# A change to a kernel

A Trainium2 kernel in Tile for eight cores. Each change is traced through the code before it is run; then its result is given, and at the end why.

## The inputs

From the reference program:

~~~python
kernel_name = 'mk_adaln_ffn_d1_seqx_r8_6dcb56'
~~~

The reference program's inputs, by name, type and shape, before any split over the cores:

~~~text
x: bfloat16 [16, 128, 256]
cond_2048: bfloat16 [16, 256]
L0_cond_ada_w: bfloat16 [256, 1536]
L0_cond_ada_b: bfloat16 [1536]
L0_cond_qkv_w: bfloat16 [256, 6144]
L0_cond_qkv_b: bfloat16 [6144]
L0_cond_out_w: bfloat16 [2048, 256]
L0_cond_out_b: bfloat16 [256]
L0_cond_ffn_w1: bfloat16 [256, 1024]
L0_cond_ffn_b1: bfloat16 [1024]
L0_cond_ffn_w2: bfloat16 [1024, 256]
L0_cond_ffn_b2: bfloat16 [256]
L0_ffn_router_w: bfloat16 [16, 256]
L0_ffn_w_gate: bfloat16 [16, 256, 176]
L0_ffn_w_up: bfloat16 [16, 256, 176]
L0_ffn_w_down: bfloat16 [16, 176, 256]
L0_ffn_sh_gate: bfloat16 [256, 704]
L0_ffn_sh_up: bfloat16 [256, 704]
L0_ffn_sh_down: bfloat16 [704, 256]
L0_ffn_sh_gate_w: bfloat16 [256, 1]
~~~

## The kernel

This version passes the check below.

~~~python
from concourse import mybir
from concourse.masks import make_identity
F32 = mybir.dt.float32
BF = mybir.dt.bfloat16
ACT = mybir.ActivationFunctionType
ALU = mybir.AluOpType
AX = mybir.AxisListType
B8 = ("core_a", "core_b", "hbm")
def input_shard_spec():
    return {"x": (B8, None, None), "cond_2048": (B8, None)}
def kernel(tc, ins, outs):
    nc = tc.nc
    out = outs[0]
    mult, add, sub = ALU.mult, ALU.add, ALU.subtract
    SC = 128 ** -0.5
    with (
        tc.sbuf_pool(name="cst", bufs=1) as cst,
        tc.sbuf_pool(name="wk", bufs=2) as wk,
        tc.psum_pool(name="ps", bufs=2) as ps,
    ):
        junk = cst.tile([128, 256], BF, name="junk")
        nc.vector.memset(junk[:], 0.25)
        ident = cst.tile([128, 128], BF, name="ident")
        make_identity(nc, ident[:])
        ones = cst.tile([1, 128], BF, name="ones")
        nc.gpsimd.memset(ones[:], 1.0)
        mhalf = cst.tile([128, 2], F32, name="mhalf")
        nc.gpsimd.memset(mhalf[:], -0.5)
        def load(shape, src, name, eng=nc.sync):
            t = cst.tile(shape, BF, name=name)
            eng.dma_start(out=t[:], in_=src)
            return t
        def row(src):
            return src.rearrange("(o f) -> o f", o=1)
        aw = ins["L0_cond_ada_w"].rearrange("(p k) n -> p k n", k=2)
        qw = ins["L0_cond_qkv_w"].rearrange("(p k) n -> p k n", k=2)
        ow = ins["L0_cond_out_w"].rearrange("(h p) f -> p h f", p=128)
        qkvw = [[None] * 3 for _ in range(4)]
        def load_qkv(g, j):
            c = j * 2048 + g * 512
            qkvw[g][j] = load([128, 2, 512], qw[:, :, c:c + 512], f"qkvw{g}_{j}")
        x_sb = load([128, 2, 256], ins["x"].rearrange("b t f -> t b f"), "x_sb")
        rowsC2 = load([2, 256], ins["cond_2048"][:, :], "rowsC2", nc.scalar)
        rowsA = load([6, 256], ins["L0_cond_ada_b"].rearrange("(c f) -> c f", f=256), "rowsA", nc.scalar)
        rowsB = load([48, 128], ins["L0_cond_qkv_b"].rearrange("(c f) -> c f", f=128), "rowsB", nc.gpsimd)
        rowsF = load([8, 128], ins["L0_cond_ffn_b1"].rearrange("(c f) -> c f", f=128), "rowsF", nc.gpsimd)
        rowO = load([1, 256], row(ins["L0_cond_out_b"]), "rowO", nc.gpsimd)
        rowF2 = load([1, 256], row(ins["L0_cond_ffn_b2"]), "rowF2", nc.gpsimd)
        abv = ins["L0_cond_ada_b"].rearrange("(o a g f) -> o a g f", o=1, a=2, g=3)
        rowsE = load([1, 2, 256], abv[:, :, 2, :], "rowsE", nc.gpsimd)
        rowsR = load([16, 256], ins["L0_ffn_router_w"][:, :], "rowsR", nc.gpsimd)
        rowG = load([1, 256], ins["L0_ffn_sh_gate_w"].rearrange("f o -> o f"), "rowG", nc.gpsimd)
        adaw1 = load([128, 2, 512], aw[:, :, 0:512], "adaw1")
        for g in range(2):
            for j in range(3):
                load_qkv(g, j)
        outw = [load([128, 4, 256], ow[:, 0:4, :], "outw0")]
        load_qkv(2, 0)
        load_qkv(2, 1)
        outw.append(load([128, 4, 256], ow[:, 4:8, :], "outw1"))
        load_qkv(2, 2)
        load_qkv(3, 0)
        load_qkv(3, 1)
        adaw2 = load([128, 2, 1024], aw[:, :, 512:1536], "adaw2")
        load_qkv(3, 2)
        outw.append(load([128, 4, 256], ow[:, 8:12, :], "outw2"))
        outw.append(load([128, 4, 256], ow[:, 12:16, :], "outw3"))
        w1 = load([128, 2, 1024], ins["L0_cond_ffn_w1"].rearrange("(p k) n -> p k n", k=2), "w1")
        w2 = load([128, 8, 256], ins["L0_cond_ffn_w2"].rearrange("(m p) f -> p m f", p=128), "w2")
        shg = load([128, 2, 704], ins["L0_ffn_sh_gate"].rearrange("(p k) n -> p k n", k=2), "shg")
        shu = load([128, 2, 704], ins["L0_ffn_sh_up"].rearrange("(p k) n -> p k n", k=2), "shu")
        shd = load([128, 5, 256], ins["L0_ffn_sh_down"][0:640, :].rearrange("(m p) f -> p m f", p=128), "shd")
        shd2 = load([64, 256], ins["L0_ffn_sh_down"][640:704, :], "shd2")
        wgr = ins["L0_ffn_w_gate"].rearrange("e (p k) i -> p e k i", k=2)
        wur = ins["L0_ffn_w_up"].rearrange("e (p k) i -> p e k i", k=2)
        wg = [load([128, 16, 176], wgr[:, :, k, :], f"wg{k}") for k in range(2)]
        wu = [load([128, 16, 176], wur[:, :, k, :], f"wu{k}") for k in range(2)]
        wd = load([128, 22, 256], ins["L0_ffn_w_down"].rearrange("e (j m) f -> (e j) m f", m=22), "wd")
        def mm(out_, lhsT, rhs, start, stop):
            return nc.tensor.matmul(out_, lhsT=lhsT, rhs=rhs, start=start, stop=stop)
        def warm(n):
            for _ in range(n):
                pw = ps.tile([128, 256], F32, name="pw", tag="mm")
                mm(pw[:], junk[:, 0:128], junk[:], True, True)
        colA = cst.tile([128, 2, 2], BF, name="colA")
        abc = cst.tile([128, 2, 6], F32, name="abc")
        adac = [None] * 6
        def cond_cols():
            pA = ps.tile([128, 2, 2], BF, name="pA", tag="tp")
            for k in range(2):
                nc.tensor.transpose(pA[:, k, :], rowsC2[:, k::2], ident[0:2, 0:2])
            nc.vector.tensor_copy(colA[:], pA[:])
        def bias_cols():
            pA = ps.tile([128, 2, 6], BF, name="pA6", tag="tp")
            for k in range(2):
                nc.tensor.transpose(pA[:, k, :], rowsA[:, k::2], ident[0:6, 0:6])
            nc.vector.tensor_copy(abc[:], pA[:])
        def ada_cols(c, w, base):
            pc = ps.tile([128, 2, 2], F32, name="pc", tag="tp")
            for k in range(2):
                for kk in range(2):
                    mm(pc[:, k, :], w[:, kk, base + k:base + 256:2], colA[:, kk, :], kk == 0, kk == 1)
            t = cst.tile([128, 2, 2], F32, name=f"adac{c}")
            adac[c] = t
            nc.vector.scalar_tensor_tensor(
                out=t[:], in0=pc[:], scalar=1.0 if c in (1, 4) else 0.0,
                in1=abc[:, :, c:c + 1].to_broadcast([128, 2, 2]), op0=add, op1=add)
        def rstd(srcs, name):
            n = len(srcs)
            mv = cst.tile([128, n, 2], F32, name=f"mv{name}")
            rs = cst.tile([128, n], F32, name=f"rs{name}")
            ve = cst.tile([128, n], F32, name=f"ve{name}")
            sts = []
            for i, src in enumerate(srcs):
                st = wk.tile([128, 6], F32, name="st")
                nc.vector.bn_stats(out=st[:], in_=src)
                sts.append(st)
            for i, st in enumerate(sts):
                nc.vector.bn_aggr(out=mv[:, i, :], in_=st[:])
            nc.vector.tensor_scalar(out=ve[:], in0=mv[:, :, 1], scalar1=1e-6, scalar2=None, op0=add)
            nc.gpsimd.tensor_tensor(out=rs[:], in0=ve[:], in1=mhalf[:, 0:n], op=ALU.pow)
            return mv, rs
        def centre(src, mv, rs, i):
            xn = wk.tile([128, 256], BF, name="xn")
            nc.vector.tensor_scalar(out=xn[:], in0=src, scalar1=mv[:, i, 0:1], scalar2=rs[:, i:i + 1], op0=sub,
                                    op1=mult)
            return xn
        def turn(xn, dst, cs, csc, b):
            pt = ps.tile([128, 2, 128], BF, name="ptx", tag="tp")
            for k in range(2):
                nc.tensor.transpose(pt[:, k, :], xn[:, k::2], ident[:])
            nc.vector.tensor_scalar(
                out=dst[:, 0, b, :], in0=pt[:, 0, :], scalar1=adac[csc][:, 0, b:b + 1],
                scalar2=adac[cs][:, 0, b:b + 1], op0=mult, op1=add)
            nc.scalar.activation(dst[:, 1, b, :], pt[:, 1, :], ACT.Identity, bias=adac[cs][:, 1, b:b + 1],
                                 scale=adac[csc][:, 1, b:b + 1])
        x1T = cst.tile([128, 2, 2, 128], BF, name="x1T")
        colB = cst.tile([128, 56], F32, name="colB")
        sq = cst.tile([128, 16], F32, name="sq")
        def qkv_bias():
            pB = ps.tile([128, 56], BF, name="pB", tag="tp")
            nc.tensor.transpose(pB[:, 0:48], rowsB[:], ident[0:48, 0:48])
            nc.tensor.transpose(pB[:, 48:56], rowsF[:], ident[0:8, 0:8])
            nc.vector.tensor_scalar(out=sq[:], in0=pB[:, 0:16], scalar1=SC, scalar2=None, op0=mult)
            nc.vector.tensor_copy(colB[:], pB[:])
        acc = []
        def start_acc():
            for b in range(2):
                a = ps.tile([128, 256], F32, name=f"acc{b}", tag=f"acc{b}", bufs=1)
                mm(a[:], ones[:], rowO[:], True, False)
                acc.append(a)
        qT = [wk.tile([128, 4, 2, 128], BF, name="qT", bufs=4) for _ in range(4)]
        kT = [wk.tile([128, 4, 2, 128], BF, name="kT", bufs=4) for _ in range(4)]
        V = [[wk.tile([128, 512], BF, name="V", bufs=8) for _ in range(2)] for _ in range(4)]
        def qk(g, which, h2):
            w = qkvw[g][0 if which == "q" else 1]
            dst = (qT if which == "q" else kT)[g]
            pq = ps.tile([128, 2, 256], F32, name="pq", tag="mm")
            for i in range(2):
                for k in range(2):
                    c = (h2 + i) * 128
                    mm(pq[:, i, :], w[:, k, c:c + 128], x1T[:, k, :, :], k == 0, k == 1)
            if which == "q":
                for i in range(2):
                    h = g * 4 + h2 + i
                    nc.scalar.activation(dst[:, h2 + i, :, :].rearrange("p b t -> p (b t)"), pq[:, i, :],
                                         ACT.Identity, bias=sq[:, h:h + 1], scale=SC)
            else:
                h0 = 16 + g * 4 + h2
                nc.vector.tensor_tensor(
                    out=dst[:, h2:h2 + 2, :, :].rearrange("p h b t -> p h (b t)"), in0=pq[:],
                    in1=colB[:, h0:h0 + 2].unsqueeze(2).to_broadcast([128, 2, 256]), op=add)
        def evac(dst, src, on_act):
            if on_act:
                nc.scalar.copy(dst, src)
            else:
                nc.vector.tensor_copy(dst, src)
        def val(g, b, on_act=True):
            pv = ps.tile([128, 512], F32, name="pv", tag="mm")
            for k in range(2):
                mm(pv[:], x1T[:, k, b, :], qkvw[g][2][:, k, :], k == 0, k == 1)
            evac(V[g][b][:], pv[:], on_act)
        gates = cst.tile([128, 2, 2, 256], F32, name="gates")
        rwT = cst.tile([128, 2, 17], BF, name="rwT")
        class Unit:
            def __init__(self, g, b):
                self.g, self.b = g, b
            def S(self):
                self.s = ps.tile([128, 4, 128], F32, name="S", tag="s")
                for i in range(4):
                    mm(self.s[:, i, :], qT[self.g][:, i, self.b, :], kT[self.g][:, i, self.b, :], True, True)
                self.nm = wk.tile([128, 4], F32, name="nm", bufs=3)
                nc.vector.tensor_reduce(out=self.nm[:], in_=self.s[:], axis=AX.X, op=ALU.max, negate=True)
                self.p = wk.tile([128, 4, 128], BF, name="P", bufs=3)
                self.zs = wk.tile([128, 4], F32, name="zs", bufs=3)
            def X(self, i0, i1):
                for i in range(i0, i1):
                    nc.scalar.activation(self.p[:, i, :], self.s[:, i, :], ACT.Exp, bias=self.nm[:, i:i + 1],
                                         scale=1.0, accum_out=self.zs[:, i:i + 1])
            def N(self, on_dve=False):
                rz = wk.tile([128, 4], F32, name="rz", bufs=3)
                nc.vector.reciprocal(rz[:], self.zs[:])
                self.pn = wk.tile([128, 4, 128], BF, name="Pn", bufs=3)
                if on_dve:
                    for i in range(4):
                        nc.vector.tensor_scalar(out=self.pn[:, i, :], in0=self.p[:, i, :], scalar1=rz[:, i:i + 1],
                                                scalar2=None, op0=mult)
                else:
                    nc.gpsimd.tensor_tensor(out=self.pn[:], in0=self.p[:],
                                            in1=rz[:].unsqueeze(2).to_broadcast([128, 4, 128]), op=mult)
            def F(self):
                pt = ps.tile([128, 4, 128], BF, name="pt", tag="tp")
                for i in range(4):
                    nc.tensor.transpose(pt[:, i, :], self.pn[:, i, :], ident[:])
                self.pT = wk.tile([128, 4, 128], BF, name="PT", bufs=3)
                nc.vector.tensor_copy(self.pT[:], pt[:])
            def V(self):
                po = ps.tile([128, 4, 128], F32, name="po", tag="tp")
                for i in range(4):
                    mm(po[:, i, :], V[self.g][self.b][:, i * 128:(i + 1) * 128], self.pT[:, i, :], True, True)
                self.oT = wk.tile([128, 4, 128], BF, name="OT", bufs=3)
                nc.vector.tensor_tensor(
                    out=self.oT[:], in0=po[:],
                    in1=colB[:, 32 + self.g * 4:36 + self.g * 4].unsqueeze(2).to_broadcast([128, 4, 128]), op=add)
            def P(self):
                for i in range(4):
                    mm(acc[self.b][:], self.oT[:, i, :], outw[self.g][:, i, :], False, self.g == 3 and i == 3)
        def gate(gi):
            c = (0, 768)[gi]
            pg = ps.tile([128, 2, 256], F32, name="pg", tag="mm")
            for b in range(2):
                for kk in range(2):
                    mm(pg[:, b, :], colA[:, kk, b:b + 1].to_broadcast([128, 128]), adaw2[:, kk, c:c + 256],
                       kk == 0, False)
                mm(pg[:, b, :], ones[:], rowsE[:, gi, :], False, True)
            evac(gates[:, gi, :, :], pg[:], gi == 0)
        sel = cst.tile([16, 16, 8], BF, name="sel")
        def router_cols():
            nc.gpsimd.tensor_copy(sel[:], ident[0:16, 0:16].unsqueeze(2).to_broadcast([16, 16, 8]))
            pC = ps.tile([128, 2, 18], BF, name="pC", tag="tp")
            for k in range(2):
                nc.tensor.transpose(pC[:, k, 0:16], rowsR[:, k::2], ident[0:16, 0:16])
                nc.tensor.transpose(pC[:, k, 16:17], rowG[:, k::2], ident[0:1, 0:1])
            nc.vector.tensor_copy(rwT[:], pC[:, :, 0:17])
        x2T = cst.tile([128, 2, 2, 128], BF, name="x2T")
        hT = cst.tile([128, 2, 2, 128], BF, name="hT")
        xr = [cst.tile([128, 256], F32, name=f"xr{b}") for b in range(2)]
        xn2, h1T, acc2, hb = [None] * 2, [None] * 2, [None] * 2, [None] * 2
        Cb, sg, cT = [None] * 2, [None] * 2, [None] * 2
        sacc, f1 = [None] * 2, [None] * 2
        stat2 = [None] * 2
        def residual(b):
            t1 = wk.tile([128, 256], F32, name="t1")
            nc.vector.tensor_tensor(out=t1[:], in0=acc[b][:], in1=gates[:, 0, b, :], op=mult)
            nc.vector.tensor_tensor(out=xr[b][:], in0=t1[:], in1=x_sb[:, b, :], op=add)
            stat2[b] = rstd([xr[b][:]], f"2{b}")
        def centre2(b):
            xn2[b] = centre(xr[b][:], stat2[b][0], stat2[b][1], 0)
        def ffn1(b, mh):
            if mh == 0:
                h1T[b] = wk.tile([128, 8, 128], BF, name="h1T")
                acc2[b] = ps.tile([128, 256], F32, name="acc2", tag=f"acc{b}", bufs=1)
                mm(acc2[b][:], ones[:], rowF2[:], True, False)
            pf = ps.tile([128, 4, 128], F32, name="pf", tag="mm")
            for i in range(4):
                m = mh * 4 + i
                for k in range(2):
                    mm(pf[:, i, :], w1[:, k, m * 128:(m + 1) * 128], x2T[:, k, b, :], k == 0, k == 1)
            for i in range(4):
                m = mh * 4 + i
                nc.scalar.activation(h1T[b][:, m, :], pf[:, i, :], ACT.Gelu, bias=colB[:, 48 + m:49 + m])
        def ffn2(b, m0, m1):
            for m in range(m0, m1):
                mm(acc2[b][:], h1T[b][:, m, :], w2[:, m, :], False, m == 7)
        def hidden(b):
            t2 = wk.tile([128, 256], F32, name="t2")
            nc.vector.tensor_tensor(out=t2[:], in0=acc2[b][:], in1=gates[:, 1, b, :], op=mult)
            hb[b] = wk.tile([128, 256], BF, name="hb")
            nc.vector.tensor_tensor(out=hb[b][:], in0=t2[:], in1=xr[b][:], op=add)
        def hidden_T(b):
            ph = ps.tile([128, 2, 128], BF, name="ph", tag="tp")
            for k in range(2):
                nc.tensor.transpose(ph[:, k, :], hb[b][:, k::2], ident[:])
            nc.vector.tensor_copy(hT[:, :, b, :], ph[:])
        def router(b):
            pl = ps.tile([128, 17], F32, name="pl", tag="tp")
            for k in range(2):
                mm(pl[:], hT[:, k, b, :], rwT[:, k, :], k == 0, k == 1)
            lg = wk.tile([128, 17], F32, name="lg")
            nc.vector.tensor_copy(lg[:], pl[:])
            m8 = wk.tile([128, 8], F32, name="m8")
            nc.vector.max(out=m8[:], in_=lg[:, 0:16])
            nmx = wk.tile([128, 1], F32, name="nmx")
            nc.vector.tensor_scalar(out=nmx[:], in0=m8[:, 0:1], scalar1=-0.5, scalar2=None, op0=mult)
            th = wk.tile([128, 16], F32, name="th")
            nc.scalar.activation(th[:], lg[:, 0:16], ACT.Tanh, bias=nmx[:], scale=0.5)
            ts = wk.tile([128, 1], F32, name="ts")
            nc.scalar.activation(ts[:], lg[:, 16:17], ACT.Tanh, scale=0.5)
            nc.vector.memset(m8[:, 4:8], 3.0e38)
            rep = wk.tile([128, 16], F32, name="rep")
            nc.vector.match_replace(out=rep[:], in_to_replace=m8[:], in_values=lg[:, 0:16], imm_value=-3.0e38)
            mask = wk.tile([128, 16], F32, name="mask")
            nc.vector.tensor_tensor(out=mask[:], in0=rep[:], in1=lg[:, 0:16], op=ALU.not_equal)
            dn = wk.tile([128, 16], F32, name="dn")
            nc.vector.tensor_scalar(out=dn[:], in0=th[:], scalar1=-1.0, scalar2=1.0, op0=mult, op1=add)
            nc.vector.reciprocal(dn[:], dn[:])
            ex = wk.tile([128, 16], F32, name="ex")
            Z = wk.tile([128, 1], F32, name="Z")
            nc.vector.scalar_tensor_tensor(out=ex[:], in0=th[:], scalar=1.0, in1=dn[:], op0=add, op1=mult,
                                           accum_out=Z[:])
            em = wk.tile([128, 16], F32, name="em")
            s4 = wk.tile([128, 1], F32, name="s4")
            nc.vector.scalar_tensor_tensor(out=em[:], in0=ex[:], scalar=1.0, in1=mask[:], op0=mult, op1=mult,
                                           accum_out=s4[:])
            den = wk.tile([128, 1], F32, name="den")
            nc.vector.scalar_tensor_tensor(out=den[:], in0=Z[:], scalar=1e-9, in1=s4[:], op0=mult, op1=ALU.max)
            rden = wk.tile([128, 1], F32, name="rden")
            nc.vector.reciprocal(rden[:], den[:])
            cmb = wk.tile([128, 16], BF, name="cmb")
            nc.vector.tensor_scalar(out=cmb[:], in0=em[:], scalar1=rden[:], scalar2=None, op0=mult)
            cT[b] = cmb
            sg[b] = cst.tile([128, 1], F32, name=f"sg{b}")
            half = 0.5 if b else 0.25
            nc.vector.tensor_scalar(out=sg[b][:], in0=ts[:], scalar1=half, scalar2=half, op0=mult, op1=add)
        def spread(b):
            pct = ps.tile([16, 128], BF, name="pct", tag="tp")
            nc.tensor.transpose(pct[:], cT[b][:], ident[:])
            ct = wk.tile([16, 128], BF, name="cT")
            nc.vector.tensor_copy(ct[:], pct[:])
            pcb = ps.tile([128, 128], F32, name="pcb", tag="tp")
            mm(pcb[:], sel[:].rearrange("a b c -> a (b c)"), ct[:], True, True)
            Cb[b] = cst.tile([128, 128], BF, name=f"Cb{b}")
            nc.vector.tensor_copy(Cb[b][:], pcb[:])
        def glu(b, tiles, gate_w, up_w, rows, by_tanh=False):
            n = len(tiles)
            pg = ps.tile([128, 4, 128], F32, name="pgg", tag="mm")
            pu = ps.tile([128, 4, 128], F32, name="puu", tag="s")
            for dst, w in ((pg, gate_w), (pu, up_w)):
                for i, t in enumerate(tiles):
                    for k in range(2):
                        mm(dst[0:rows, i, :], w(k, t), hT[:, k, b, :], k == 0, k == 1)
            act = wk.tile([128, 4, 128], BF, name="act", bufs=4)
            if by_tanh:
                tg = wk.tile([128, 4, 128], F32, name="tg")
                tw = wk.tile([128, 4, 128], F32, name="tw")
                nc.scalar.activation(tg[0:rows, 0:n, :], pg[0:rows, 0:n, :], ACT.Tanh, scale=0.5)
                nc.vector.scalar_tensor_tensor(out=tw[0:rows, 0:n, :], in0=tg[0:rows, 0:n, :], scalar=1.0,
                                               in1=pg[0:rows, 0:n, :], op0=add, op1=mult)
                nc.vector.tensor_tensor(out=act[0:rows, 0:n, :], in0=pu[0:rows, 0:n, :], in1=tw[0:rows, 0:n, :],
                                        op=mult)
            else:
                sl = wk.tile([128, 4, 128], BF, name="sl")
                nc.scalar.activation(sl[0:rows, 0:n, :], pg[0:rows, 0:n, :], ACT.Silu)
                nc.vector.tensor_tensor(out=act[0:rows, 0:n, :], in0=pu[0:rows, 0:n, :], in1=sl[0:rows, 0:n, :],
                                        op=mult)
            return act
        SH = (((0, 1, 2), 128), ((3, 4), 128), ((5,), 64))
        sha = [[None] * 3 for _ in range(2)]
        def shared_up(b, j):
            tiles, rows = SH[j]
            gw = lambda k, t: shg[:, k, t * 128:min(704, (t + 1) * 128)]
            uw = lambda k, t: shu[:, k, t * 128:min(704, (t + 1) * 128)]
            sha[b][j] = glu(b, tiles, gw, uw, rows, by_tanh=(b == 0))
        def shared_down(b, j):
            tiles, rows = SH[j]
            if j == 0:
                sacc[b] = ps.tile([128, 256], F32, name="sacc", tag=f"acc{b}", bufs=1)
            for i, t in enumerate(tiles):
                mm(sacc[b][:], sha[b][j][0:rows, i, :], shd[:, t, :] if t < 5 else shd2[:], t == 0, t == 5)
        def finish_shared(b):
            f1[b] = cst.tile([128, 256], F32, name=f"f1{b}")
            nc.vector.scalar_tensor_tensor(out=f1[b][:], in0=sacc[b][:], scalar=sg[b][:], in1=x_sb[:, b, :],
                                           op0=mult, op1=add)
        def routed(b):
            racc = ps.tile([128, 256], F32, name="racc", tag=f"acc{b}", bufs=1)
            def w(t_):
                return lambda k, t: t_[k].rearrange("p e (j m) -> p (e j) m", m=22)[:, :, t]
            for i0 in range(0, 22, 4):
                tiles = tuple(range(i0, min(22, i0 + 4)))
                n = len(tiles)
                a = glu(b, tiles, w(wg), w(wu), 128)
                a2 = wk.tile([128, 4, 128], BF, name="a2", bufs=4)
                nc.vector.tensor_tensor(out=a2[:, 0:n, :], in0=a[:, 0:n, :],
                                        in1=Cb[b][:].unsqueeze(1).to_broadcast([128, n, 128]), op=mult)
                for i, t in enumerate(tiles):
                    mm(racc[:], a2[:, i, :], wd[:, t, :], t == 0, t == 21)
            mine = cst.tile([128, 256], BF, name=f"mine{b}")
            nc.vector.tensor_tensor(out=mine[:], in0=racc[:], in1=f1[b][:], op=add)
            return mine
        every = [cst.tile([128, 8, 256], BF, name=f"every{b}") for b in range(2)]
        def send(b, mine):
            with tc.collective(replica_groups=[list(range(8))], shared_outs=[every[b][:]], sems=1) as cc:
                (recv,) = cc.sems
                cc.remote_dma_broadcast_einops(every[b][:], mine[:], remote_sem=recv, repeat="R p f -> S p R f")
                cc.wait_inc(recv, 16, acquire=[every[b][:]])
            nc.sync.dma_start(out=out.rearrange("(r b) t f -> b t r f", b=2)[b], in_=every[b][:])
        U = [Unit(g, b) for g, b in ((0, 0), (0, 1), (1, 0), (2, 0), (1, 1), (3, 0), (2, 1), (3, 1))]
        ET = mybir.EngineType
        with tc.manual_schedule(engines={ET.PE, ET.Activation, ET.DVE, ET.Pool}):
            dummy = cst.tile([1, 2], F32, name="dummy")
            nc.scalar.activation(dummy[:], junk[0:1, 0:2], ACT.Exp)
            warm(13)
            mv, rs = rstd([x_sb[:, b, :] for b in range(2)], "1")
            cond_cols()
            warm(4)
            xn = [centre(x_sb[:, b, :], mv, rs, b) for b in range(2)]
            bias_cols()
            warm(1)
            ada_cols(1, adaw1, 256)
            ada_cols(0, adaw1, 0)
            warm(2)
            for b in range(2):
                turn(xn[b], x1T, 0, 1, b)
                warm(1)
            qkv_bias()
            qk(0, "q", 0), qk(0, "k", 0), qk(0, "q", 2), qk(0, "k", 2)
            val(0, 0, False), U[0].S()
            start_acc()
            def nop():
                pass
            def slot(s, qa=nop, ka=nop, qb=nop, kb=nop, vv=nop, mid=nop):
                U[s].X(0, 2)
                qa()
                if s < 7:
                    U[s + 1].S()
                ka()
                U[s].X(2, 4)
                if s >= 2:
                    U[s - 2].P()
                qb()
                mid()
                U[s].N(s == 7)
                if s >= 1:
                    U[s - 1].F()
                kb()
                if s >= 1:
                    U[s - 1].V()
                vv()
            def qki(g, w, h2):
                return lambda: qk(g, w, h2)
            def vi(g, b, on_act=True):
                return lambda: val(g, b, on_act)
            slot(0, qki(1, "q", 0), qki(1, "k", 0), qki(1, "q", 2), qki(1, "k", 2))
            slot(1, qki(2, "q", 0), qki(2, "k", 0), qki(2, "q", 2), qki(2, "k", 2), vi(0, 1))
            slot(2, qki(3, "q", 0), qki(3, "k", 0), kb=vi(1, 0))
            slot(3, qki(3, "q", 2), qki(3, "k", 2), kb=vi(2, 0))
            slot(4, ka=vi(1, 1, False), qb=vi(3, 0), kb=lambda: gate(0))
            slot(5, ka=vi(2, 1), kb=lambda: (ada_cols(3, adaw2, 256), ada_cols(4, adaw2, 512)))
            slot(6, ka=vi(3, 1), kb=router_cols)
            slot(7, mid=lambda: residual(0), kb=lambda: gate(1))
            centre2(0)
            U[6].P(), turn(xn2[0], x2T, 3, 4, 0), U[7].F(), ffn1(0, 0), U[7].V(), ffn1(0, 1), U[7].P()
            residual(1), ffn2(0, 0, 8), hidden(0), hidden_T(0), centre2(1)
            shared_up(0, 0), router(0), shared_up(0, 1), turn(xn2[1], x2T, 3, 4, 1)
            ffn1(1, 0), ffn1(1, 1), shared_down(0, 0), shared_up(0, 2), spread(0), shared_down(0, 1)
            ffn2(1, 0, 8), shared_down(0, 2), hidden(1), finish_shared(0), hidden_T(1)
        m = routed(0)
        send(0, m)
        router(1), spread(1)
        for j in range(3):
            shared_up(1, j), shared_down(1, j)
        finish_shared(1)
        m = routed(1)
        send(1, m)
~~~

## The check

Each version is built for the chip and then run in the instruction-level simulator with its race detector on. The run must end, and the outputs must be finite and agree with the reference within bounds. A version can fail by a data race, a semaphore race, a deadlock, NaN or inf, wrong values, a read of memory that it has not written, or a refusal by the build. The simulator fills memory that was never written with NaN and refuses most reads of bytes that still belong to an earlier tile. Tile gives a tile its slot at its first write; tiles of one tag take their slots in the order in which the code first writes them, while other ready work may be reordered; a deadlock over slots is found when the kernel is built.

## Change 1, to the kernel above

~~~diff
--- before.py
+++ after.py
@@ -43,28 +43,19 @@
         rowsC2 = load([2, 256], ins["cond_2048"][:, :], "rowsC2", nc.scalar)
         rowsA = load([6, 256], ins["L0_cond_ada_b"].rearrange("(c f) -> c f", f=256), "rowsA", nc.scalar)
         rowsB = load([48, 128], ins["L0_cond_qkv_b"].rearrange("(c f) -> c f", f=128), "rowsB", nc.gpsimd)
-        rowsF = load([8, 128], ins["L0_cond_ffn_b1"].rearrange("(c f) -> c f", f=128), "rowsF", nc.gpsimd)
-        rowO = load([1, 256], row(ins["L0_cond_out_b"]), "rowO", nc.gpsimd)
-        rowF2 = load([1, 256], row(ins["L0_cond_ffn_b2"]), "rowF2", nc.gpsimd)
-        abv = ins["L0_cond_ada_b"].rearrange("(o a g f) -> o a g f", o=1, a=2, g=3)
-        rowsE = load([1, 2, 256], abv[:, :, 2, :], "rowsE", nc.gpsimd)
-        rowsR = load([16, 256], ins["L0_ffn_router_w"][:, :], "rowsR", nc.gpsimd)
-        rowG = load([1, 256], ins["L0_ffn_sh_gate_w"].rearrange("f o -> o f"), "rowG", nc.gpsimd)
         adaw1 = load([128, 2, 512], aw[:, :, 0:512], "adaw1")
-        for g in range(2):
-            for j in range(3):
-                load_qkv(g, j)
-        outw = [load([128, 4, 256], ow[:, 0:4, :], "outw0")]
-        load_qkv(2, 0)
-        load_qkv(2, 1)
-        outw.append(load([128, 4, 256], ow[:, 4:8, :], "outw1"))
+        outw = [None] * 4
+        def load_out(g):
+            outw[g] = load([128, 4, 256], ow[:, g * 4:g * 4 + 4, :], f"outw{g}")
+        for g, j in ((0, 0), (0, 1), (1, 0), (1, 1), (0, 2), (2, 0), (2, 1), (3, 0), (3, 1), (1, 2)):
+            load_qkv(g, j)
+        load_out(0)
         load_qkv(2, 2)
-        load_qkv(3, 0)
-        load_qkv(3, 1)
+        load_out(1)
+        load_qkv(3, 2)
+        load_out(2)
+        load_out(3)
         adaw2 = load([128, 2, 1024], aw[:, :, 512:1536], "adaw2")
-        load_qkv(3, 2)
-        outw.append(load([128, 4, 256], ow[:, 8:12, :], "outw2"))
-        outw.append(load([128, 4, 256], ow[:, 12:16, :], "outw3"))
         w1 = load([128, 2, 1024], ins["L0_cond_ffn_w1"].rearrange("(p k) n -> p k n", k=2), "w1")
         w2 = load([128, 8, 256], ins["L0_cond_ffn_w2"].rearrange("(m p) f -> p m f", p=128), "w2")
         shg = load([128, 2, 704], ins["L0_ffn_sh_gate"].rearrange("(p k) n -> p k n", k=2), "shg")
@@ -105,11 +96,22 @@
             nc.vector.scalar_tensor_tensor(
                 out=t[:], in0=pc[:], scalar=1.0 if c in (1, 4) else 0.0,
                 in1=abc[:, :, c:c + 1].to_broadcast([128, 2, 2]), op0=add, op1=add)
+        small = {}
+        def small_loads():
+            for name, shape, src in (
+                ("O", [1, 256], row(ins["L0_cond_out_b"])),
+                ("E", [1, 256], row(ins["L0_cond_ada_b"][512:768])),
+                ("F10", [4, 128], ins["L0_cond_ffn_b1"].rearrange("(h c f) -> h c f", h=2, f=128)[0]),
+                ("F11", [4, 128], ins["L0_cond_ffn_b1"].rearrange("(h c f) -> h c f", h=2, f=128)[1]),
+                ("F2", [1, 256], row(ins["L0_cond_ffn_b2"])),
+                ("R", [16, 256], ins["L0_ffn_router_w"][:, :]),
+                ("G", [1, 256], ins["L0_ffn_sh_gate_w"].rearrange("f o -> o f")),
+            ):
+                small[name] = load(shape, src, f"row{name}", nc.gpsimd)
         def rstd(srcs, name):
             n = len(srcs)
             mv = cst.tile([128, n, 2], F32, name=f"mv{name}")
             rs = cst.tile([128, n], F32, name=f"rs{name}")
-            ve = cst.tile([128, n], F32, name=f"ve{name}")
             sts = []
             for i, src in enumerate(srcs):
                 st = wk.tile([128, 6], F32, name="st")
@@ -117,6 +119,7 @@
                 sts.append(st)
             for i, st in enumerate(sts):
                 nc.vector.bn_aggr(out=mv[:, i, :], in_=st[:])
+            ve = cst.tile([128, n], F32, name=f"ve{name}")
             nc.vector.tensor_scalar(out=ve[:], in0=mv[:, :, 1], scalar1=1e-6, scalar2=None, op0=add)
             nc.gpsimd.tensor_tensor(out=rs[:], in0=ve[:], in1=mhalf[:, 0:n], op=ALU.pow)
             return mv, rs
@@ -126,28 +129,26 @@
                                     op1=mult)
             return xn
         def turn(xn, dst, cs, csc, b):
-            pt = ps.tile([128, 2, 128], BF, name="ptx", tag="tp")
-            for k in range(2):
-                nc.tensor.transpose(pt[:, k, :], xn[:, k::2], ident[:])
-            nc.vector.tensor_scalar(
-                out=dst[:, 0, b, :], in0=pt[:, 0, :], scalar1=adac[csc][:, 0, b:b + 1],
-                scalar2=adac[cs][:, 0, b:b + 1], op0=mult, op1=add)
-            nc.scalar.activation(dst[:, 1, b, :], pt[:, 1, :], ACT.Identity, bias=adac[cs][:, 1, b:b + 1],
+            pt = [ps.tile([128, 128], BF, name=f"ptx{k}", tag=("tp", "s")[k]) for k in range(2)]
+            for k in range(2):
+                nc.tensor.transpose(pt[k][:], xn[:, k::2], ident[:])
+            nc.vector.tensor_scalar(out=dst[:, 0, b, :], in0=pt[0][:], scalar1=adac[csc][:, 0, b:b + 1],
+                                    scalar2=adac[cs][:, 0, b:b + 1], op0=mult, op1=add)
+            nc.scalar.activation(dst[:, 1, b, :], pt[1][:], ACT.Identity, bias=adac[cs][:, 1, b:b + 1],
                                  scale=adac[csc][:, 1, b:b + 1])
         x1T = cst.tile([128, 2, 2, 128], BF, name="x1T")
-        colB = cst.tile([128, 56], F32, name="colB")
+        colB = cst.tile([128, 48], F32, name="colB")
         sq = cst.tile([128, 16], F32, name="sq")
         def qkv_bias():
-            pB = ps.tile([128, 56], BF, name="pB", tag="tp")
-            nc.tensor.transpose(pB[:, 0:48], rowsB[:], ident[0:48, 0:48])
-            nc.tensor.transpose(pB[:, 48:56], rowsF[:], ident[0:8, 0:8])
+            pB = ps.tile([128, 48], BF, name="pB", tag="tp")
+            nc.tensor.transpose(pB[:], rowsB[:], ident[0:48, 0:48])
             nc.vector.tensor_scalar(out=sq[:], in0=pB[:, 0:16], scalar1=SC, scalar2=None, op0=mult)
             nc.vector.tensor_copy(colB[:], pB[:])
         acc = []
         def start_acc():
             for b in range(2):
                 a = ps.tile([128, 256], F32, name=f"acc{b}", tag=f"acc{b}", bufs=1)
-                mm(a[:], ones[:], rowO[:], True, False)
+                mm(a[:], ones[:], small["O"][:], True, False)
                 acc.append(a)
         qT = [wk.tile([128, 4, 2, 128], BF, name="qT", bufs=4) for _ in range(4)]
         kT = [wk.tile([128, 4, 2, 128], BF, name="kT", bufs=4) for _ in range(4)]
@@ -180,7 +181,7 @@
             for k in range(2):
                 mm(pv[:], x1T[:, k, b, :], qkvw[g][2][:, k, :], k == 0, k == 1)
             evac(V[g][b][:], pv[:], on_act)
-        gates = cst.tile([128, 2, 2, 256], F32, name="gates")
+        gates = cst.tile([128, 2, 256], F32, name="gates")
         rwT = cst.tile([128, 2, 17], BF, name="rwT")
         class Unit:
             def __init__(self, g, b):
@@ -225,63 +226,65 @@
             def P(self):
                 for i in range(4):
                     mm(acc[self.b][:], self.oT[:, i, :], outw[self.g][:, i, :], False, self.g == 3 and i == 3)
-        def gate(gi):
-            c = (0, 768)[gi]
+        def gate():
             pg = ps.tile([128, 2, 256], F32, name="pg", tag="mm")
             for b in range(2):
                 for kk in range(2):
-                    mm(pg[:, b, :], colA[:, kk, b:b + 1].to_broadcast([128, 128]), adaw2[:, kk, c:c + 256],
-                       kk == 0, False)
-                mm(pg[:, b, :], ones[:], rowsE[:, gi, :], False, True)
-            evac(gates[:, gi, :, :], pg[:], gi == 0)
+                    mm(pg[:, b, :], colA[:, kk, b:b + 1].to_broadcast([128, 128]), adaw2[:, kk, 0:256], kk == 0, False)
+                mm(pg[:, b, :], ones[:], small["E"][:], False, True)
+            evac(gates[:], pg[:], True)
         sel = cst.tile([16, 16, 8], BF, name="sel")
+        four = cst.tile([4, 4, 128], BF, name="four")
         def router_cols():
+            nc.gpsimd.tensor_copy(four[:], ident[0:4, 0:4].unsqueeze(2).to_broadcast([4, 4, 128]))
             nc.gpsimd.tensor_copy(sel[:], ident[0:16, 0:16].unsqueeze(2).to_broadcast([16, 16, 8]))
             pC = ps.tile([128, 2, 18], BF, name="pC", tag="tp")
             for k in range(2):
-                nc.tensor.transpose(pC[:, k, 0:16], rowsR[:, k::2], ident[0:16, 0:16])
-                nc.tensor.transpose(pC[:, k, 16:17], rowG[:, k::2], ident[0:1, 0:1])
+                nc.tensor.transpose(pC[:, k, 0:16], small["R"][:, k::2], ident[0:16, 0:16])
+                nc.tensor.transpose(pC[:, k, 16:17], small["G"][:, k::2], ident[0:1, 0:1])
             nc.vector.tensor_copy(rwT[:], pC[:, :, 0:17])
         x2T = cst.tile([128, 2, 2, 128], BF, name="x2T")
         hT = cst.tile([128, 2, 2, 128], BF, name="hT")
-        xr = [cst.tile([128, 256], F32, name=f"xr{b}") for b in range(2)]
-        xn2, h1T, acc2, hb = [None] * 2, [None] * 2, [None] * 2, [None] * 2
+        xr = [cst.tile([128, 256], BF, name=f"xr{b}") for b in range(2)]
+        xn2, h1T, acc2, pf = [None] * 2, [None] * 2, [None] * 2, [[None] * 2 for _ in range(2)]
         Cb, sg, cT = [None] * 2, [None] * 2, [None] * 2
         sacc, f1 = [None] * 2, [None] * 2
         stat2 = [None] * 2
         def residual(b):
             t1 = wk.tile([128, 256], F32, name="t1")
-            nc.vector.tensor_tensor(out=t1[:], in0=acc[b][:], in1=gates[:, 0, b, :], op=mult)
+            nc.vector.tensor_tensor(out=t1[:], in0=acc[b][:], in1=gates[:, b, :], op=mult)
             nc.vector.tensor_tensor(out=xr[b][:], in0=t1[:], in1=x_sb[:, b, :], op=add)
             stat2[b] = rstd([xr[b][:]], f"2{b}")
         def centre2(b):
             xn2[b] = centre(xr[b][:], stat2[b][0], stat2[b][1], 0)
+        xrT = cst.tile([128, 2, 2, 128], BF, name="xrT")
+        def residual_T(b):
+            px = ps.tile([128, 2, 128], BF, name="px", tag="tp")
+            for k in range(2):
+                nc.tensor.transpose(px[:, k, :], xr[b][:, k::2], ident[:])
+            nc.vector.tensor_copy(xrT[:, :, b, :], px[:])
+        def ffn_bias(b):
+            h1T[b] = wk.tile([128, 8, 128], BF, name="h1T")
+            acc2[b] = ps.tile([128, 2, 128], F32, name="acc2", tag=f"acc{b}", bufs=1)
+            for mh in range(2):
+                pf[b][mh] = ps.tile([128, 4, 128], F32, name="pf", tag="mm")
+                mm(pf[b][mh][:], small[f"F1{mh}"][:], four[:].rearrange("a b c -> a (b c)"), True, False)
         def ffn1(b, mh):
-            if mh == 0:
-                h1T[b] = wk.tile([128, 8, 128], BF, name="h1T")
-                acc2[b] = ps.tile([128, 256], F32, name="acc2", tag=f"acc{b}", bufs=1)
-                mm(acc2[b][:], ones[:], rowF2[:], True, False)
-            pf = ps.tile([128, 4, 128], F32, name="pf", tag="mm")
+            p = pf[b][mh]
             for i in range(4):
                 m = mh * 4 + i
                 for k in range(2):
-                    mm(pf[:, i, :], w1[:, k, m * 128:(m + 1) * 128], x2T[:, k, b, :], k == 0, k == 1)
-            for i in range(4):
-                m = mh * 4 + i
-                nc.scalar.activation(h1T[b][:, m, :], pf[:, i, :], ACT.Gelu, bias=colB[:, 48 + m:49 + m])
-        def ffn2(b, m0, m1):
-            for m in range(m0, m1):
-                mm(acc2[b][:], h1T[b][:, m, :], w2[:, m, :], False, m == 7)
+                    mm(p[:, i, :], w1[:, k, m * 128:(m + 1) * 128], x2T[:, k, b, :], False, i == 3 and k == 1)
+            nc.scalar.activation(h1T[b][:, mh * 4:mh * 4 + 4, :], p[:], ACT.Gelu)
+        def ffn2(b):
+            for k in range(2):
+                mm(acc2[b][:, k, :], small["F2"][:, k::2], ones[:], True, False)
+                for m in range(8):
+                    mm(acc2[b][:, k, :], w2[:, m, k::2], h1T[b][:, m, :], False, m == 7)
         def hidden(b):
-            t2 = wk.tile([128, 256], F32, name="t2")
-            nc.vector.tensor_tensor(out=t2[:], in0=acc2[b][:], in1=gates[:, 1, b, :], op=mult)
-            hb[b] = wk.tile([128, 256], BF, name="hb")
-            nc.vector.tensor_tensor(out=hb[b][:], in0=t2[:], in1=xr[b][:], op=add)
-        def hidden_T(b):
-            ph = ps.tile([128, 2, 128], BF, name="ph", tag="tp")
-            for k in range(2):
-                nc.tensor.transpose(ph[:, k, :], hb[b][:, k::2], ident[:])
-            nc.vector.tensor_copy(hT[:, :, b, :], ph[:])
+            for k in range(2):
+                nc.vector.scalar_tensor_tensor(out=hT[:, k, b, :], in0=acc2[b][:, k, :], scalar=adac[5][:, k, b:b + 1],
+                                               in1=xrT[:, k, b, :], op0=mult, op1=add)
         def router(b):
             pl = ps.tile([128, 17], F32, name="pl", tag="tp")
             for k in range(2):
@@ -394,7 +397,7 @@
                 cc.remote_dma_broadcast_einops(every[b][:], mine[:], remote_sem=recv, repeat="R p f -> S p R f")
                 cc.wait_inc(recv, 16, acquire=[every[b][:]])
             nc.sync.dma_start(out=out.rearrange("(r b) t f -> b t r f", b=2)[b], in_=every[b][:])
-        U = [Unit(g, b) for g, b in ((0, 0), (0, 1), (1, 0), (2, 0), (1, 1), (3, 0), (2, 1), (3, 1))]
+        U = [Unit(g, b) for g, b in ((0, 0), (0, 1), (1, 0), (2, 0), (3, 0), (1, 1), (2, 1), (3, 1))]
         ET = mybir.EngineType
         with tc.manual_schedule(engines={ET.PE, ET.Activation, ET.DVE, ET.Pool}):
             dummy = cst.tile([1, 2], F32, name="dummy")
@@ -405,6 +408,7 @@
             warm(4)
             xn = [centre(x_sb[:, b, :], mv, rs, b) for b in range(2)]
             bias_cols()
+            small_loads()
             warm(1)
             ada_cols(1, adaw1, 256)
             ada_cols(0, adaw1, 0)
@@ -414,46 +418,56 @@
                 warm(1)
             qkv_bias()
             qk(0, "q", 0), qk(0, "k", 0), qk(0, "q", 2), qk(0, "k", 2)
-            val(0, 0, False), U[0].S()
-            start_acc()
+            U[0].S()
             def nop():
                 pass
-            def slot(s, qa=nop, ka=nop, qb=nop, kb=nop, vv=nop, mid=nop):
+            def full(s, qa, ka, qb, kb, vv):
                 U[s].X(0, 2)
                 qa()
-                if s < 7:
-                    U[s + 1].S()
+                U[s + 1].S()
                 ka()
                 U[s].X(2, 4)
                 if s >= 2:
                     U[s - 2].P()
                 qb()
-                mid()
-                U[s].N(s == 7)
+                U[s].N()
                 if s >= 1:
                     U[s - 1].F()
                 kb()
                 if s >= 1:
                     U[s - 1].V()
                 vv()
+            def lean(s, va=nop, vb=nop, mid=nop):
+                U[s].X(0, 4)
+                if s < 7:
+                    U[s + 1].S()
+                va()
+                if s >= 4:
+                    U[s - 2].V()
+                vb()
+                U[s - 1].F()
+                U[s - 2].P()
+                mid()
+                U[s].N(s == 7)
             def qki(g, w, h2):
                 return lambda: qk(g, w, h2)
             def vi(g, b, on_act=True):
                 return lambda: val(g, b, on_act)
-            slot(0, qki(1, "q", 0), qki(1, "k", 0), qki(1, "q", 2), qki(1, "k", 2))
-            slot(1, qki(2, "q", 0), qki(2, "k", 0), qki(2, "q", 2), qki(2, "k", 2), vi(0, 1))
-            slot(2, qki(3, "q", 0), qki(3, "k", 0), kb=vi(1, 0))
-            slot(3, qki(3, "q", 2), qki(3, "k", 2), kb=vi(2, 0))
-            slot(4, ka=vi(1, 1, False), qb=vi(3, 0), kb=lambda: gate(0))
-            slot(5, ka=vi(2, 1), kb=lambda: (ada_cols(3, adaw2, 256), ada_cols(4, adaw2, 512)))
-            slot(6, ka=vi(3, 1), kb=router_cols)
-            slot(7, mid=lambda: residual(0), kb=lambda: gate(1))
-            centre2(0)
-            U[6].P(), turn(xn2[0], x2T, 3, 4, 0), U[7].F(), ffn1(0, 0), U[7].V(), ffn1(0, 1), U[7].P()
-            residual(1), ffn2(0, 0, 8), hidden(0), hidden_T(0), centre2(1)
-            shared_up(0, 0), router(0), shared_up(0, 1), turn(xn2[1], x2T, 3, 4, 1)
-            ffn1(1, 0), ffn1(1, 1), shared_down(0, 0), shared_up(0, 2), spread(0), shared_down(0, 1)
-            ffn2(1, 0, 8), shared_down(0, 2), hidden(1), finish_shared(0), hidden_T(1)
+            full(0, qki(1, "q", 0), qki(1, "k", 0), qki(1, "q", 2), qki(1, "k", 2), vi(0, 0, False))
+            start_acc()
+            full(1, qki(2, "q", 0), qki(2, "k", 0), qki(2, "q", 2), qki(2, "k", 2), vi(0, 1))
+            full(2, qki(3, "q", 0), qki(3, "k", 0), qki(3, "q", 2), qki(3, "k", 2), vi(1, 0))
+            lean(3, vi(2, 0, False), vi(3, 0))
+            lean(4, vi(1, 1), gate)
+            lean(5, vi(2, 1), lambda: [ada_cols(c, adaw2, c * 256 - 512) for c in (3, 4, 5)])
+            lean(6, vi(3, 1), router_cols)
+            lean(7, vb=lambda: residual(0))
+            U[6].V(), centre2(0), ffn_bias(0), U[7].F(), U[6].P(), turn(xn2[0], x2T, 3, 4, 0), residual_T(0)
+            ffn1(0, 0), U[7].V(), ffn1(0, 1), U[7].P()
+            residual(1), ffn2(0), hidden(0), centre2(1)
+            shared_up(0, 0), ffn_bias(1), router(0), turn(xn2[1], x2T, 3, 4, 1), residual_T(1)
+            ffn1(1, 0), ffn1(1, 1), shared_up(0, 1), shared_down(0, 0), shared_up(0, 2), spread(0), shared_down(0, 1)
+            ffn2(1), hidden(1), shared_down(0, 2), finish_shared(0)
         m = routed(0)
         send(0, m)
         router(1), spread(1)
~~~

### Trace

1. The hunks in diff order:
- Load list: `rowsF`, `rowO`, `rowF2`, `rowsE`, `rowsR`, `rowG` go; the `qkvw`/`outw` DMAs are reordered.
- `small_loads` adds seven Pool-queue DMAs. The `ve` tile moves.
- `turn` uses two PSUM tiles, tags `tp` and `s`.
- `colB` shrinks to 48 columns. `start_acc` reads `small["O"]`. `gates` loses a dimension.
- `four` is new. `xr` becomes BF16. `xrT` and `residual_T` are new.
- `ffn_bias` seeds two `mm` banks. `ffn2` and `hidden` produce transposed results.
- Unit order changes; `full` and `lean` replace `slot`; the tail is reordered.

2. Load list. `load_qkv` runs for ten pairs, then (2,2) and (3,2): all twelve of 4×3. `load_out(0..3)` fills every `outw` entry with `ow[:, 4g:4g+4, :]`, the earlier ranges. No entry stays `None`.

3. `small` keys: "O", "E", "F10", "F11", "F2", "R", "G". Readers use `small["O"]`, `small["E"]`, `small[f"F1{mh}"]` with mh 0 and 1, `small["F2"]`, `small["R"]`, `small["G"]`. Is any read before `small_loads()`? The call follows `bias_cols()`; the first reader is `start_acc()` after `full(0, ...)`. Tile orders each DMA before its reader. "E" is `[512:768]`, chunk 2, the same bytes as `abv[:, 0, 2, :]`. The old row for chunk 5 is not loaded, so chunk 5 must arrive elsewhere (step 6).

4. `turn`: `ptx0` in `tp`, `ptx1` in `s`, each a BF16 [128,128] transpose, so DVE and ACT read different banks. The `s` tag has two slots: both early `turn` calls finish before `U[0].S()` needs the first one back, and ACT's read frees it. In the tail, `s` holders are U6 and U7, already read by `X(0, 4)`. PSUM banks: `tp` 2, `s` 2, `mm` 2, `acc0`, `acc1`, eight in all, unchanged.

5. `colB` at 48: K reads 16..31, V reads 32..47; the 48+ reader, `ffn1`'s bias, is gone. No index passes the end.

6. `ada_cols(c, adaw2, c * 256 - 512)` for 3, 4, 5 gives bases 256, 512, 768. `adaw2` begins at column 512, so base 768 is 1280..1535, chunk 5. `abc[:, :, 5:6]` exists, and the added scalar for c=5 is 0.0. `adac[5]` is [128, k, b], F32, so `adac[5][:, k, b:b + 1]` is a legal pointer scalar holding the old second gate.

7. Attention order, units 0..7 = (0,0),(0,1),(1,0),(2,0),(3,0),(1,1),(2,1),(3,1). `full(0)` makes q/k of group 1, `full(1)` group 2, `full(2)` group 3. S: U2 (g=1) in `full(1)`, U3 (g=2) in `full(2)`, U4 (g=3) in `lean(3)`; each group is complete by then.
F: U0 in full(1), U1 in full(2), U2 in lean(3), up to U6 in lean(7), U7 in the tail. V: U0 in full(1), U1 in full(2). Is U2.V skipped at the seam, since `lean(3)` has none? `lean(4)` does `U[2].V()` through `s >= 4`, then lean(5) U3, lean(6) U4, lean(7) U5, tail U6 and U7.
P: U0 in full(2), U1 in lean(3), U2 in lean(4) after its V, U3, U4, U5 in lean(7), U6 and U7 in the tail. Each unit has one of each, V always before P.

8. V operands: val(0,0) in full(0), (0,1) full(1), (1,0) full(2), (2,0) and (3,0) lean(3), (1,1) lean(4), (2,1) lean(5), (3,1) lean(6). U2.V in lean(4) reads (1,0); U5.V in lean(7) reads (1,1); U7.V reads (3,1). All are written earlier.

9. `acc[0]` receives U0, U2, U3, U4; the last, g=3, carries stop in lean(6), before `residual(0)` in lean(7). `acc[1]` receives U1, U5, U6, U7 and stops before `residual(1)`. `gates` is written in lean(4).

10. Slots: can the in-order queues lock? `PT` with 3 bufs holds two live units in lean (V of s-2, F of s-1). `OT` is written and used in the same lean. `S(s+1)` takes the slot of S(s-1), freed by X(s-1), an earlier ACT step. DVE's `N(s)` waits only on X(s), issued before. Pool runs N6, then the pow of `residual(0)`, which `centre2(0)` awaits; N6 needs only an earlier DVE reciprocal. No cycle appears.

11. `ffn_bias(0)` takes both `mm` slots; until both Gelus, the code between uses only `tp`, `s` and the acc tags. Then `shared_up(0,0)` takes one slot, and `ffn_bias(1)` takes the other and waits for `pgg`. Its readers are ACT Tanh and the DVE product, both issued earlier and dependent on nothing after. `shared_up(0,1)` follows both ffn1(1) calls. This also drains.

12. FFN bias values: lhsT [4,128], rhs `four` as [4,512], giving out[p, i·128+t] = F[i,p], bias of m = 4·mh+i. `four` is written in `router_cols`, lean(6), by Pool in SBUF, before its first read. Could the chunk matmuls wipe or lose the bias? The seed has start=True over the whole 2 KiB bank; later ones have start=False. The Trainium skill's PSUM page states that such a matmul adds where the bit is set, so all 512 columns gain the bias. Stop appears only at i=3, k=1; the same page says the last flag has no observable effect on the chip.

13. `ffn2`: for k=0 the ten-column-free run is one seed plus eight m; then k=1 starts with True in the same bank. That clears bits, not data, and group k=0 has ended, so its sums stand. lhsT `w2[:, m, k::2]` yields partition p = feature 2p+k, matching `xr[b][:, k::2]` in `xrT` and the F2 seed. `acc2[0]` is first written after `residual(0)` read `acc[0]`, and `sacc` comes after `hidden(0)`.

14. `hidden` has one PSUM input, one SBUF input and a BF16 SBUF output, legal on VectorE. `xrT[b]` is written by `residual_T(b)` before. BF16 `xr` adds one rounding, similar to the former rounding of `hb`; `bn_stats` already took BF16 `x_sb`. Values near a top-four tie could shift slightly.

15. Space: `gates`, `xr`, `t2` and `hb` shrink or go by more than `xrT` and `four` add.

16. Every suspicion closes. The riskiest new access is the Gelu read of the seeded `pf` bank, closed by the start=True seed over all columns with start=False after it. Residual risk is the rounding of `xr` and the partial stop. A pass is forecast.

Verdict before the run: it passes the check (chance of passing: 86 in 100).

### Result

The version passed the check.

## Why change 1 passed

A near version deadlocked:

~~~text
concourse.bass_interp.DeadlockException: Deadlock detected!
Tile pgg_881 (needed by I-883, InstMatmult from kernel.py::71) is waiting for a slot of tag 'mm' of pool 'ps' (bufs=2); all of that tag's slots are held by pf_871, pf_876.
If the tiles on a line above must be live at the same time, raise bufs= for their tag or give some of them another tag.
Core 0, ins I-884, InstMatmult from kernel.py::71 deadlocked waiting for instruction I-883, InstMatmult from kernel.py::71 to start in instruction I-884
Core 0, ins I-885, InstMatmult from kernel.py::71 deadlocked waiting for instruction I-884, InstMatmult from kernel.py::71 to start in instruction I-885
~~~

From that version to this one (the hunks that bear on the fault; 4 others are left out):

~~~diff
--- before.py
+++ after.py
@@ -464,6 +465,6 @@
             U[6].V(), centre2(0), ffn_bias(0), U[7].F(), U[6].P(), turn(xn2[0], x2T, 3, 4, 0), residual_T(0)
             ffn1(0, 0), U[7].V(), ffn1(0, 1), U[7].P()
-            residual(1), ffn2(0), hidden(0), centre2(1), ffn_bias(1)
-            shared_up(0, 0), router(0), turn(xn2[1], x2T, 3, 4, 1), residual_T(1)
+            residual(1), ffn2(0), hidden(0), centre2(1)
+            shared_up(0, 0), ffn_bias(1), router(0), turn(xn2[1], x2T, 3, 4, 1), residual_T(1)
             ffn1(1, 0), ffn1(1, 1), shared_up(0, 1), shared_down(0, 0), shared_up(0, 2), spread(0), shared_down(0, 1)
             ffn2(1), hidden(1), shared_down(0, 2), finish_shared(0)
~~~

The weakest place is tag `mm` with two slots, because `ffn_bias` seeds two `pf` tiles ahead of the matmuls that finish them. Only the Gelus in `ffn1(1, 0)` and `ffn1(1, 1)` release that pair. Any `mm` tile first written on PE between the seeds and the matmuls of `ffn1(1, 0)` can never get a slot.

The near version called `ffn_bias(1)` before `shared_up(0, 0)`. Both slots then belonged to `pf_871` and `pf_876`. `pgg_881`, wanted by I-883, waited on them, while the PE work completing them stood behind I-883 in program order. The message names the holders and the waiter, and I-884 and I-885 queue behind. That version produced no program.

Here the line reads `shared_up(0, 0), ffn_bias(1), router(0), ...`. `pgg` takes its slot first. One `pf` takes the other, and the second `pf` waits for the Tanh and the DVE product that read `pgg`; both are issued earlier and need nothing later. From there to `ffn1(1, 1)`, `router`, `turn` and `residual_T` write only tags `tp` and `s` of pool `ps`.

A second risk is closed by the single seed over all 512 columns. Four start=True seeds, one per chunk, would share one bank. By the Trainium skill's PSUM page each clears the whole bank's bits, so the biases of chunks 0 to 2 would be overwritten (not run).

The trace in hindsight. The forecast was right. Step 11 decided it: `pgg` is first, and its readers depend on nothing later. Step 12 closed the seeding.

False details:
- Step 10, "`OT` is written and used in the same lean": `lean(3)` runs `U[1].P()` on an `OT` written in `full(2)`.
- Step 10, "N6 needs only an earlier DVE reciprocal": it also reads `self.p`, written by the ACT Exps.
- Step 13, "ten-column-free run": one seed plus eight `m` is nine matmuls.
- Step 4, "In the tail, `s` holders are U6 and U7": that holds for the first tail `turn` only; before the second, `ptx1` of the first and `puu` of `shared_up(0, 0)` have taken those slots, and the readers of `ptx1` are issued earlier.
- Step 10, "`N(s)` waits only on X(s)": its reciprocal also needs an `rz` slot, which from the fourth unit on is freed by Pool's N(s-3), issued earlier.

None moves the outcome. The pass settles step 16's doubts, the rounding of `xr` and the stop set only at `i == 3 and k == 1`, for this check only; the chip was not run.

To carry over. When seeds are issued ahead of the matmuls that finish them, count the tag's slots they hold; if they hold them all and `manual_schedule` fixes PE's order, check that no other tile of that tag is first written on PE before the matmuls that finish the first of them. Also check that one start=True covers everything seeded in a bank for groups that have not ended.
